# A change to a kernel

A Trainium2 kernel in raw Bass. Each change is traced through the code before it is run; then its result is given, and at the end why.

## The inputs

The reference program's inputs, by name, type and shape:

~~~text
x: float32 [3125, 256]
src: int32 [53125]
dst: int32 [53125]
edge_attr_10: float32 [53125, 10]
edge_attr_4: float32 [53125, 4]
edge_attr_64: float32 [53125, 64]
L0_gnn_W1l: float32 [512, 256]
L0_gnn_b1: float32 [512]
L0_gnn_W1r: float32 [512, 256]
L0_gnn_W2l: float32 [256, 512]
L0_gnn_b2: float32 [256]
L0_gnn_W2r: float32 [256, 512]
L1_gnn_W1: float32 [256, 576]
L1_gnn_b1: float32 [256]
L1_gnn_W2: float32 [256, 256]
L1_gnn_b2: float32 [256]
L1_gnn_W_ih: float32 [768, 256]
L1_gnn_b_ih: float32 [768]
L1_gnn_W_hh: float32 [768, 256]
L1_gnn_b_hh: float32 [768]
L2_gnn_eps: float32 [1]
L2_gnn_W1: float32 [256, 512]
L2_gnn_b1: float32 [512]
L2_gnn_W2: float32 [512, 256]
L2_gnn_b2: float32 [256]
L2_gnn_gamma: float32 [256]
L2_gnn_beta: float32 [256]
L3_gnn_w_00_0: float32 [64, 64]
L3_gnn_w_11_0: float32 [64, 64]
L3_gnn_w_01_1: float32 [64, 64]
L3_gnn_w_10_1: float32 [64, 64]
L3_gnn_fc_w1: float32 [10, 64]
L3_gnn_fc_w2: float32 [64, 1]
~~~

## The kernel

This version passes the check below. Parts that the changes do not touch are left out, as marked.

~~~python
from contextlib import ExitStack
import concourse.bass as bass
from concourse import mybir
F32 = mybir.dt.float32
I32 = mybir.dt.int32
ALU = mybir.AluOpType
ACT = mybir.ActivationFunctionType
AX = mybir.AxisListType
ds = bass.ds
P = 128
N_NODES = 3125
N_EDGES = 53125
D = 256
H = 512
MUL = 64
ED = 64
RAD = 10
NT = -(-N_NODES // P)
NP = NT * P
LAST = N_NODES - (NT - 1) * P
GT = 8
RING = 2 * GT
TURNS = -(-N_EDGES // (P * RING))
ET = TURNS * RING
EP = ET * P
NG = ET // GT
WIN = P
ROWS = NP + P
AW = D + 1
SLOT = 520
QAT = 260
# ... lines 32 to 37 stand in the diff
BNC = 125
EPS = 1e-5
SILU_NORM = 1.679177
ALPHA = (2.0 * MUL) ** -0.5
COEF = ALPHA * SILU_NORM / 8.0 / 4.0
PLAIN, GRU, ANG = range(3)
def gnn_program(nc, t_in, out):
    ctx = ExitStack()
    with ctx:
        def sb(name, shape, dt=F32):
            return ctx.enter_context(nc.sbuf_tensor(name, shape, dt))
        def sem(name):
            return ctx.enter_context(nc.semaphore(name))
# ... lines 51 to 63 left out
        iota_row = sb("iota_row", [P, 2 * P])
        iota_p = sb("iota_p", [P, 1])
        dump = sb("dump", [P, 1])
        lower = sb("lower", [P, P])
# ... lines 68 to 70 left out
        src_f = sb("src_f", [P, ET])
        dst_f = sb("dst_f", [P, ET])
        dup = sb("dup", [P, ET])
        sidx_src = sb("sidx_src", [P, ET], I32)
        rel = sb("rel", [P, ET])
        sidx_dst = rel[:, :].bitcast(I32)
# ... lines 77 to 80 left out
        rows_a = rows_f[:, :].bitcast(I32)
        rows_b = sb("rows_b", [P, 2 * GT * P], I32)
# ... lines 83 to 90 left out
        glo_i = sb("glo_i", [P, NG], I32)
# ... lines 92 to 97 left out
        agg = sb("agg", [P, (NT + 1) * AW])
        ring = sb("ring", [P, RING * SLOT])
# ... lines 100 to 102 left out
        eq = eq_f[:, :].rearrange("p (s k n) -> p s k n", s=EQS, k=4)
        wide = sb("wide", [P, 2, AW])
        shift = sb("shift", [P, 2, 2 * P])
        qwin = sb("qwin", [P, 2, D])
        onehot_t = sb("onehot_t", [P, 2, P])
        ea = sb("ea", [ED, 2, GT * P])
        coef_f = sb("coef_f", [P, ET * 4])
        coef = coef_f[:, :].rearrange("p (t k) -> p t k", k=4)
        radial = dup
        spare = eq_f[:, 0:ET]
        dup_col = sb("dup_col", [P, RING])
# ... lines 114 to 122 left out
        wb = sb("wb", [P, 272])
        bnst = qwin[:, :, :].rearrange("p a b -> p (a b)")[:, 0:12 * (N_NODES // BNC)].rearrange(
            "p (c b s) -> p c b s", c=2, s=6)
# ... lines 126 to 133 stand in the diff
        def tmp(j, a, b):
            return ring[:, j * TMP + a:j * TMP + b]
        s_const = sem("s_const")
        s_const_v = sem("s_const_v")
        s_load = sem("s_load")
# ... lines 139 to 142 left out
        s_rows = [sem(f"s_rows{h}") for h in range(2)]
        s_rows_d = [sem(f"s_rows_d{h}") for h in range(2)]
        s_rows_w = [sem(f"s_rows_w{h}") for h in range(2)]
        s_ea = [sem(f"s_ea{h}") for h in range(2)]
        s_qwin = [sem(f"s_qwin{h}") for h in range(2)]
        s_deq = sem("s_deq")
        s_dcnt = sem("s_dcnt")
        s_dcol = sem("s_dcol")
        s_sidx = sem("s_sidx")
        s_rad_m = sem("s_rad_m")
# ... lines 153 to 158 stand in the diff
        s_q = [sem(f"s_q{k}") for k in range(RING)]
        s_eq = sem("s_eq")
        s_sum = sem("s_sum")
        s_out = sem("s_out")
        s_wide = sem("s_wide")
        s_shift = sem("s_shift")
        s_shifted = sem("s_shifted")
        s_added = sem("s_added")
# ... lines 167 to 182 left out
        s_ready = sem("s_ready")
# ... lines 184 to 189 left out
        s_tr = sem("s_tr")
        s_trc = sem("s_trc")
# ... lines 192 to 196 left out
        s_st = [sem(f"s_st{j}") for j in range(NB)]
# ... lines 198 to 201 left out
        s_fin = sem("s_fin")
        s_waited = {e.engine: sem(f"s_waited{n}") for n, e in enumerate((nc.gpsimd, nc.vector, nc.sync))}
        s_end = sem("s_end")
        def done(q, i, j):
            return NB + NT * q + NB * i + j + 1
        def freed(q, i, j):
            return NT * q + NB * i + j + 1
        def tile(q, i, v):
            return RING + ET * q + RING * i + v + 1
        def group(q, i, h):
            return 2 + NG * q + 2 * i + h + 1
# ... lines 213 to 218 left out
        def waited(eng):
            eng.sem_inc(s_waited[eng.engine], 1)
        NODE_TURNS = (0, NTURNS)
        EDGE_TURNS = (0, TURNS)
        HEAD_TURNS = (0, TURNS - 1)
        DST_PASSES = {0: 0, 1: 1, 3: 2, 4: 3}
        TABLES = {0: table0, 1: table1, 2: table_p, 3: table3, 4: table4}
        LOADS = 16 * 5
        def stored(turns):
            return 16 + 16 * turns
        def rows_row(edge_list, t):
            return edge_list[0:1, ds(t * P, GT * P)].to_broadcast([P, GT * P])
# ... lines 231 to 234 left out
        def _(sp):
# ... lines 236 to 238 left out
            for c in range(NTURNS):
                sp.dma_start(x[:, c * NB * D:(c + 1) * NB * D].rearrange("p (k d) -> p k d", d=D),
                             t_in["x"].rearrange("(k p) d -> p k d", p=P)[:, c * NB:(c + 1) * NB, :]).then_inc(s_st[c], 16)
            sp.dma_start(fc1[:, :], t_in["fc_w1"]).then_inc(s_load, 16)
            sp.dma_start(fc2[:, :], t_in["fc_w2"]).then_inc(s_load, 16)
# ... lines 244 to 248 left out
            def store_h(q, table):
                with sp.Fori(*NODE_TURNS) as i:
                    for j in range(NB):
# ... lines 252 to 271 stand in the diff
                for h in range(2):
                    sp.dma_start(rows_a[:, h * GT * P:(h + 1) * GT * P],
# ... lines 274 to 302 stand in the diff
            sp.dma_start(wb[:, 0:256], t_in["L0_b2"].to_broadcast([P, D])).then_inc(s_w, 16)
            sp.dma_start(wb[:, 256:260], t_in["L0_b1"]).then_inc(s_w, 16)
            dst_pass(0)
            with sp.Fori(*NODE_TURNS) as i:
                for j in range(NB):
                    sp.wait_ge(s_a2, done(0, i, j))
                    sp.dma_start(table1[node(i, j, P), :], tmp(j, 256, 512)).then_inc(s_st[j], 16)
            sp.wait_ge(s_v[4], done(0, NTURNS - 1, NB - 1))
            sp.dma_start(wt[:, 0:1024], t_in["L1_w1ab"]).then_inc(s_w, 16)
            sp.dma_start(wb[:, 0:256], t_in["L1_b1"].to_broadcast([P, D])).then_inc(s_w, 16)
# ... lines 313 to 328 left out
            def gru_half(i, h):
                half = slice(h * GT * P, (h + 1) * GT * P)
# ... lines 331 to 452 left out
                def turn(i, last=False):
                    for h in range(2):
                        pool.wait_ge(s_gidx, (NG + 1) * p + 2 * i + h + 2)
                        for v in range(GT * h, GT * h + GT):
                            if scatters:
                                scatter(p, i, v)
                            if not (last and h):
                                gather(p, i, v + GT, second)
# ... lines 461 to 501 left out
        def _(act):
# ... lines 503 to 508 left out
            def ln_out(q, i, j, store, users=()):
                if j == 0:
                    act.wait_ge(s_lnmv, done(q, i, NB - 1))
                    nc.scalar.activation(std[:, :], mv[:, :, 1], ACT.Sqrt, bias=eps[:, 0:1]).then_inc(s_sd, 1)
                    act.wait_ge(s_lnrs, NTURNS * q + i + 1)
                act.wait_ge(s_lnc, done(q, i, j))
                if store:
                    act.wait_ge(s_st[j], stored(store[0] + i))
                for s, n in users:
                    act.wait_ge(s, n)
                nc.scalar.activation(tmp(j, 256, 512), tmp(j, 0, 256), ACT.Copy,
                                     scale=rstd[:, j:j + 1]).then_inc(s_h, 1)
# ... lines 521 to 555 stand in the diff
                    act.wait_ge(s_tr, done(1, i, j))
                    nc.scalar.copy(tmp(j, 1024, 1280), bank[j][:, 0:256]).then_inc(s_trc2, 1)
                for j in range(NB):
# ... lines 559 to 563 left out
                for j in range(NB):
                    act.wait_ge(s_m2, done(0, i, j))
                    act.wait_ge(s_st[j], stored(NTURNS + i))
                    nc.scalar.copy(tmp(j, 256, 512), bank[j][:, 0:256]).then_inc(s_a2, 1)
# ... lines 568 to 653 left out
        def _(pe):
# ... lines 655 to 669 left out
            pe.matmul(bank[7][:, 256:256 + 2 * NG], ones[0:NG, :], gdiag[:, :, :].rearrange("p a b -> p (a b)"),
                      start=True, stop=True).then_inc(s_grp_pe, 1)
            with pe.Fori(*NODE_TURNS) as i:
                for j in range(NB):
# ... lines 674 to 709 stand in the diff
                pe.wait_ge(s_ready, p + 1)
# ... lines 711 to 735 stand in the diff
                for j in range(NB):
                    pe.wait_ge(s_v[1], done(0, i, j))
                    pe.wait_ge(s_a2, freed(0, i, j))
                    pe.wait_ge(s_v[2], freed(0, i, j))
                    transposes(j, 0).then_inc(s_tr, 1)
# ... lines 741 to 875 left out
        def _(dve):
# ... lines 877 to 882 left out
            for s in (s_lnst, s_lnmv, s_lnc, s_trc, *s_v[1:8]):
                dve.sem_inc(s, NB)
            dve.sem_inc(s_zadd, RING)
# ... lines 886 to 892 stand in the diff
            V.tensor_scalar(lower[:, :], iota_row[:, 0:P], iota_p[:, 0:1], None, ALU.is_lt).then_inc(s_const_v, 1)
            dve.wait_ge(s_load, LOADS)
            V.tensor_copy(src_f[:, :], src_i[:, :])
            V.tensor_copy(dst_f[:, :], dst_i[:, :]).then_inc(s_cast, 1)
# ... lines 897 to 901 left out
            V.tensor_reduce(gmc[:, 0:1], bank[7][0:NG, 0:P], AX.X, ALU.min).then_inc(s_grp, 1)
            V.tensor_reduce(gmc[:, 1:2], bank[7][0:NG, P:2 * P], AX.X, ALU.max).then_inc(s_grp, 1)
# ... lines 904 to 920 left out
            def ln(q, i, first=None):
# ... lines 922 to 935 left out
                dve.wait_ge(s_sd, NTURNS * q + i + 1)
                V.reciprocal(rstd[:, :], std[:, :]).then_inc(s_lnrs, 1)
            for j in range(NB):
                dve.wait_ge(s_st[j], 16)
            with dve.Fori(*NODE_TURNS) as i:
                ln(0, i)
# ... lines 942 to 986 stand in the diff
            def indices(p, k, sidx, second, last):
                i, h = k
                if sidx is not None:
                    V.tensor_copy(scatter_idx[:, h, :], sidx[:, ds(RING * i + GT * h, GT)])
# ... lines 991 to 995 left out
                else:
                    dve.wait_ge(s_sum, tile(DST_PASSES[p], i, GT * h - 1))
                if second:
                    V.tensor_copy(gather_idx2[:, 1 - h, :], dst_i[:, ds(RING * i + GT * h + GT, GT)])
                V.tensor_copy(gather_idx[:, 1 - h, :], src_i[:, ds(RING * i + GT * h + GT, GT)]).then_inc(s_gidx, 1)
            def first_indices(second):
# ... lines 1002 to 1063 stand in the diff
            deg = agg[:, 0:NT * AW].rearrange("p (k w) -> p k w", w=AW)[:, :, D:AW].rearrange("p k w -> p (k w)")
            V.tensor_scalar(inv_deg[:, :], deg, 1.0, None, ALU.max).then_inc(s_wx, 1)
            dve.wait_ge(s_wx, 1)
# ... lines 1067 to 1069 left out
            with dve.Fori(*NODE_TURNS) as i:
                for j in range(NB):
                    dve.wait_ge(s_tr, freed(1, i, j))
                    V.tensor_scalar(tmp(j, 0, 256), agg[:, ds((NB * i + j) * AW, D)], inv_deg[:, ds(NB * i + j, 1)], None,
                                    ALU.mult).then_inc(s_v[1], 1)
# ... lines 1075 to 1087 left out
            with dve.Fori(*NODE_TURNS) as i:
# ... lines 1089 to 1094 left out
                def first(j):
# ... lines 1096 to 1111 left out
                def window(i, v):
                    h, u = v // GT, v % GT
                    if u == 0:
                        dve.wait_ge(s_rows_w[h], 16 * (i + 1))
                    dve.wait_ge(s_eap, tile(0, i, v - 2))
                    V.tensor_scalar(onehot_t[:, v % 2, :], rows_a[:, v * P:v * P + P], gbp[:, ds(2 * i + h, 1)], None,
                                    ALU.is_equal).then_inc(s_eqt, 1)
                def turn(i, last=False):
                    for h in range(2):
                        dve.wait_ge(s_go_src, tile(0, i, GT * h - GT + 1))
                        indices(2, (i, h), sidx_src, not is_local, last and h == 1)
                        dve.wait_ge(s_rows[h], 16 * (TURNS + i + 1))
                        for u in range(GT):
                            v = GT * h + u
                            if is_local and u == 0:
                                window(i, v)
                            if is_local and u + 1 < GT:
                                window(i, v + 1)
                            dve.wait_ge(s_gsum, tile(0, i, v - EQS))
                            V.tensor_scalar(eq[:, v % EQS, 0, :], rows_b[:, v * P:v * P + P], src_f[:, ds(RING * i + v, 1)],
                                            None, ALU.is_equal).then_inc(s_geq, 1)
                            dve.wait_ge(s_eap, tile(0, i, v))
                            dve.wait_ge(s_g[v], 16 * (2 * TURNS + i + 1))
                            V.tensor_tensor(z[:, v % EQS, 0:D], bank[v % 4][:, 0:D], slot(v, 0, D), ALU.add
                                            ).then_inc(s_zadd if is_local else s_zadd0, 1)
                            if not is_local:
                                dve.wait_ge(s_q[v], 16 * (i + 1))
                                dve.wait_ge(s_zadd0, tile(0, i, v))
                                V.tensor_tensor(z[:, v % EQS, 0:D], z[:, v % EQS, 0:D], slot(v, QAT, QAT + D), ALU.add
                                                ).then_inc(s_zadd, 1)
# ... lines 1142 to 1212 left out
            with dve.Fori(*NODE_TURNS) as i:
# ... lines 1214 to 1219 left out
                for j in range(NB):
                    dve.wait_ge(s_tr, done(5, i, j))
                    V.tensor_tensor(x[:, node(i, j, D)], x[:, node(i, j, D)], bank[j][:, 0:256], ALU.add).then_inc(s_v[2], 1)
                def first(j):
                    dve.wait_ge(s_v[2], done(3, i, j))
                ln(3, i, first)
            for j in range(NB):
                dve.wait_ge(s_st[j], stored(NTURNS * 5))
            make_ready(4)
# ... lines 1229 to 1239 stand in the diff
    from concourse.bass_utils import run_bass_kernel_spmd
    def get(name):
        return np.asarray(inputs[name])
    def padded(a, n, value=0):
        more = np.full((n - a.shape[0],) + a.shape[1:], value, a.dtype)
        return np.concatenate([a, more], 0)
    def chunks(w):
        k, n = w.shape
# ... lines 1248 to 1259 stand in the diff
        "x": padded(get("x"), NP),
        "src_cols": np.ascontiguousarray(src.reshape(ET, P).T),
        "dst_cols": np.ascontiguousarray(dst.reshape(ET, P).T),
# ... lines 1263 to 1269 stand in the diff
        "L0_w2lr": chunks(np.concatenate([get("L0_gnn_W2l").T, get("L0_gnn_W2r").T], 1)),
        "L0_b1": column(get("L0_gnn_b1")),
        "L0_b2": get("L0_gnn_b2").reshape(1, D),
        "L1_w1ab": chunks(np.concatenate([w1[0:D], w1[D:2 * D]], 1)),
# ... lines 1274 to 1283 left out
        "L2_b1": column(get("L2_gnn_b1")),
        "L2_b2": column(get("L2_gnn_b2")),
        "L2_gamma": column(get("L2_gnn_gamma")),
# ... lines 1287 to 1294 stand in the diff
    for name, a in arrays.items():
        t_in[name] = nc.dram_tensor(f"in_{name}", a.shape, mybir.dt.from_np(a.dtype), kind="ExternalInput").ap()
    out = nc.dram_tensor("out", (N_NODES, D), F32, kind="ExternalOutput").ap()
# ... lines 1298 to 1300 left out
~~~

## The check

Each version is built for the chip and then run in the instruction-level simulator with its race detector on. The run must end, and the outputs must be finite and agree with the reference within bounds. A version can fail by a data race, a semaphore race, a deadlock, NaN or inf, wrong values, a read of memory that it has not written, or a refusal by the build. The simulator fills memory that was never written with NaN and refuses most reads of bytes that still belong to an earlier tile.

## Change 1, to the kernel above

~~~diff
--- before.py
+++ after.py
@@ -32,6 +32,7 @@
 NB = 5
 NTURNS = NT // NB
 TMP = RING * SLOT // NB
+GRP = GT * P
 EQS = 4
 OUTS = 8
 ZEROS = 4
@@ -126,8 +127,11 @@
         bnmv = sb("bnmv", [P, 2, 2])
         bncol = sb("bncol", [P, 3, 2])
         w1c = sb("w1c", [ED, D])
-        fc1 = sb("fc1", [RAD, MUL])
-        fc2 = sb("fc2", [MUL, 1])
+        fc1 = sb("fc1", [2 * RAD, 2 * MUL])
+        fc2 = sb("fc2", [2 * MUL, 2])
+        silu = z[:, :, :].rearrange("p a b -> p (a b)")[:, 0:GRP]
+        recv_now = sb("recv_now", [P, 2, GT])
+        coef_now = sb("coef_now", [P, 2, 4 * GT])
         bank = [ctx.enter_context(nc.psum_tensor(f"bank{b}", [P, 512], F32)) for b in range(8)]
         def slot(s, a, b):
             return ring[:, s * SLOT + a:s * SLOT + b]
@@ -153,6 +157,10 @@
         s_rad_a = sem("s_rad_a")
         s_rad_o = sem("s_rad_o")
         s_rad = sem("s_rad")
+        s_recv = sem("s_recv")
+        s_coefs = sem("s_coefs")
+        s_weigh = sem("s_weigh")
+        s_msg = sem("s_msg")
         s_coef = sem("s_coef")
         s_gidx = sem("s_gidx")
         s_g = [sem(f"s_g{k}") for k in range(RING)]
@@ -252,20 +260,6 @@
                         sp.wait_ge(s_h, done(q[0], i, j))
                         sp.dma_start(table[node(i, j, P), :], tmp(j, 256, 512)).then_inc(s_st[j], 16)
             store_h((0,), table0)
-            for h in range(2):
-                sp.dma_start(rows_b[:, h * GT * P:(h + 1) * GT * P], rows_row(t_in["src_row"], GT * h)).then_inc(s_rows[h], 16)
-            with sp.Fori(*HEAD_TURNS) as i:
-                for h in range(2):
-                    sp.wait_ge(s_deq, RING * i + GT * (h + 1))
-                    sp.dma_start(rows_b[:, h * GT * P:(h + 1) * GT * P],
-                                 rows_row(t_in["src_row"], RING * i + RING + GT * h)).then_inc(s_rows[h], 16)
-            for h in range(2):
-                sp.dma_start(ea[0:RAD, h, :], t_in["edge_attr_10"][:, h * GT * P:(h + 1) * GT * P]).then_inc(s_ea[h], 16)
-            with sp.Fori(*HEAD_TURNS) as i:
-                for h in range(2):
-                    sp.wait_ge(s_rad_m, group(0, i, h))
-                    sp.dma_start(ea[0:RAD, h, :],
-                                 t_in["edge_attr_10"][:, ds((RING * i + RING + GT * h) * P, GT * P)]).then_inc(s_ea[h], 16)
             sp.wait_ge(s_local, 1)
             local = sp.value_load(local_i[0:1, 0:1], min_val=0, max_val=1)
             with sp.If(local == 0):
@@ -274,29 +268,52 @@
                                  rows_row(t_in["dst_row"], GT * h)).then_inc(s_rows_d[h], 16)
                 with sp.Fori(*HEAD_TURNS) as i:
                     for h in range(2):
-                        sp.wait_ge(s_deq, ET + RING * i + GT * (h + 1))
+                        sp.wait_ge(s_deq, RING * i + GT * (h + 1))
                         sp.dma_start(rows_a[:, h * GT * P:(h + 1) * GT * P],
                                      rows_row(t_in["dst_row"], RING * i + RING + GT * h)).then_inc(s_rows_d[h], 16)
             with sp.Else():
                 sp.nop()
+            def rows_of(p, i, h, general):
+                half, t = slice(h * GT * P, (h + 1) * GT * P), RING * i + GT * h
+                if general:
+                    sp.dma_start(rows_a[:, half], rows_row(t_in["dst_row"], t)).then_inc(s_rows_d[h], 16)
+                if p == 0:
+                    sp.dma_start(rows_b[:, half], rows_row(t_in["src_row"], t)).then_inc(s_rows[h], 16)
+                if p == 1:
+                    sp.dma_start(ea[0:2 * RAD, h, 0:GRP // 2],
+                                 t_in["edge_attr_10"][:, ds(t * (P // 2), GRP // 2)]).then_inc(s_ea[h], 16)
+            def dst_loads(p, general):
+                d = DST_PASSES[p]
+                for h in range(2):
+                    rows_of(p, 0, h, general)
+                if not general and p > 1:
+                    return
+                with sp.Fori(1, TURNS) as i:
+                    for h in range(2):
+                        if general:
+                            sp.wait_ge(s_eq, ET * d + RING * i + GT * (h + 1) - RING)
+                            waited(sp)
+                        if p == 0:
+                            sp.wait_ge(s_deq, ET * int(general) + RING * i + GT * (h + 1) - RING)
+                            waited(sp)
+                        if p == 1:
+                            sp.wait_ge(s_rad_m, group(0, i, h - 2))
+                            waited(sp)
+                        rows_of(p, i, h, general)
             def dst_pass(p):
                 d = DST_PASSES[p]
+                sp.wait_ge(s_ready, p + 1)
                 with sp.If(local == 0):
-                    sp.wait_ge(s_ready, p + 1)
-                    for h in range(2):
-                        sp.dma_start(rows_a[:, h * GT * P:(h + 1) * GT * P],
-                                     rows_row(t_in["dst_row"], GT * h)).then_inc(s_rows_d[h], 16)
-                    with sp.Fori(*HEAD_TURNS) as i:
-                        for h in range(2):
-                            sp.wait_ge(s_eq, ET * d + RING * i + GT * (h + 1))
-                            sp.dma_start(rows_a[:, h * GT * P:(h + 1) * GT * P],
-                                         rows_row(t_in["dst_row"], RING * i + RING + GT * h)).then_inc(s_rows_d[h], 16)
+                    dst_loads(p, True)
                     for c in range(2):
                         sp.wait_ge(s_chain_dst[c], chain_base(d) + 16 * (ET // 2))
                     sp.dma_start(agg[:, 0:NT * AW].rearrange("p (k w) -> p k w", w=AW),
                                  sums_dst[0].rearrange("(k p) w -> p k w", p=P)[:, 0:NT, :]).then_inc(s_agg_dst, 16)
                 with sp.Else():
-                    sp.nop()
+                    if p < 2:
+                        dst_loads(p, False)
+                    else:
+                        sp.nop()
             sp.dma_start(wt[:, 0:1024], t_in["L0_w1l"]).then_inc(s_w, 16)
             sp.dma_start(wt[:, 1024:2048], t_in["L0_w1r"]).then_inc(s_w, 16)
             sp.dma_start(wt[:, 2048:4096], t_in["L0_w2lr"]).then_inc(s_w, 16)
@@ -521,35 +538,55 @@
             with act.Fori(*NODE_TURNS) as i:
                 for j in range(NB):
                     ln_out(0, i, j, (0,), [(s_tr, freed(0, i, j))])
-            silu = [ring[0:MUL, h * GT * P:(h + 1) * GT * P] for h in range(2)]
-            for j in range(NB):
-                act.wait_ge(s_st[j], stored(NTURNS))
-            act.wait_ge(s_tr, done(0, NTURNS - 1, NB - 1))
-            with act.Fori(*EDGE_TURNS) as i:
-                for h in range(2):
-                    act.wait_ge(s_rad_m, group(0, i, h))
-                    act.wait_ge(s_rad_o, group(0, i, h - 2))
-                    for b in range(2):
-                        mm = nc.scalar.activation(silu[h][:, 512 * b:512 * b + 512], bank[2 * h + b][0:MUL, :],
-                                                  ACT.Silu, scale=RAD ** -0.5)
-                    mm.then_inc(s_rad_a, 1)
             act.wait_ge(s_local, 1)
             local = act.value_load(local_i[0:1, 0:1], min_val=0, max_val=1)
+            def weigh(i, v):
+                act.wait_ge(s_g[v], 16 * (4 * TURNS + i + 1))
+                nc.scalar.activation(slot(v, 0, D), slot(v, 0, D), ACT.Copy,
+                                     scale=coef_now[:, v // GT, 4 * (v % GT):4 * (v % GT) + 1]).then_inc(s_weigh, 1)
+            def radial_hidden(i, h, first_bank):
+                act.wait_ge(s_rad_m, group(0, i, h))
+                act.wait_ge(s_rad_o, group(0, i, h - 2))
+                nc.scalar.activation(silu[:, h * 512:h * 512 + 512], bank[first_bank + h][:, :], ACT.Silu,
+                                     scale=RAD ** -0.5).then_inc(s_rad_a, 1)
             def dst_pass(p):
                 d = DST_PASSES[p]
                 w = D if p == 4 else AW
                 with act.If(local == 0):
                     with act.Fori(*EDGE_TURNS) as i:
                         for v in range(RING):
+                            if p == 4 and v % 2 == 0:
+                                if v % GT == 0:
+                                    act.wait_ge(s_coefs, group(0, i, v // GT))
+                                weigh(i, v)
+                                weigh(i, v + 1)
                             act.wait_ge(s_sum, tile(d, i, v))
                             act.wait_ge(s_go_dst, tile(d, i, v - OUTS + 2))
                             nc.scalar.copy(outs[:, v % OUTS, 0:w], bank[v % 4][:, 0:w]).then_inc(s_out, 1)
+                            if p == 1 and v % GT == 1:
+                                radial_hidden(i, v // GT, 4)
                 with act.Else():
-                    with act.Fori(*EDGE_TURNS) as i:
+                    def window(i, h):
+                        act.wait_ge(s_sum, tile(d, i, GT * h + GT - 1))
+                        act.wait_ge(s_shifted, group(d, i, h - 2))
+                        nc.scalar.copy(wide[:, h % 2, 0:w], bank[4 + h % 2][:, 0:w]).then_inc(s_wide, 1)
+                    def turn(i, first=False):
                         for h in range(2):
-                            act.wait_ge(s_sum, tile(d, i, GT * h + GT - 1))
-                            act.wait_ge(s_shifted, group(d, i, h - 2))
-                            nc.scalar.copy(wide[:, h, 0:w], bank[4 + h][:, 0:w]).then_inc(s_wide, 1)
+                            if p == 4:
+                                act.wait_ge(s_coefs, group(0, i, h))
+                                for u in range(GT):
+                                    weigh(i, GT * h + u)
+                                    if u == 2 and not (first and h == 0):
+                                        window(i, h - 1)
+                            else:
+                                if p == 1:
+                                    radial_hidden(i, h, 0)
+                                window(i, h)
+                    turn(0, True)
+                    with act.Fori(1, TURNS) as i:
+                        turn(i)
+                    if p == 4:
+                        window(TURNS - 1, 1)
             dst_pass(0)
             with act.Fori(*NODE_TURNS) as i:
                 for j in range(NB):
@@ -674,36 +711,29 @@
                     pe.wait_ge(s_h, done(0, i, j))
                     pe.wait_ge(s_trc, freed(0, i, j))
                     transposes(j, 256).then_inc(s_tr, 1)
-            pe.wait_ge(s_load, LOADS)
-            pe.wait_ge(s_trc, done(0, NTURNS - 1, NB - 1))
-            with pe.Fori(*EDGE_TURNS) as i:
-                for h in range(2):
-                    pe.wait_ge(s_ea[h], 16 * (i + 1))
-                    pe.wait_ge(s_rad_a, group(0, i, h - 2))
-                    for b in range(2):
-                        mm = pe.matmul(bank[2 * h + b][0:MUL, :], fc1[:, :], ea[0:RAD, h, 512 * b:512 * b + 512],
-                                       start=True, stop=True)
-                    mm.then_inc(s_rad_m, 1)
-                    pe.wait_ge(s_rad_a, group(0, i, h))
-                    pe.wait_ge(s_rad, group(0, i, h - 2))
-                    for u in range(GT):
-                        mm = pe.matmul(bank[4 + h][:, u:u + 1], ring[0:MUL, h * GT * P + u * P:h * GT * P + u * P + P],
-                                       fc2[:, :], start=True, stop=True)
-                    mm.then_inc(s_rad_o, 1)
             pe.wait_ge(s_local, 1)
             local = pe.value_load(local_i[0:1, 0:1], min_val=0, max_val=1)
-            def products(p, v, to, start, stop):
-                m = eq[:, v % EQS, :, :]
-                if p != 4:
-                    return pe.matmul(to[:, 0:AW], m[:, 0, :], slot(v, 0, AW), start=start, stop=stop)
-                pe.matmul(to[:, 0:D], m[:, 0, :], slot(v, 0, D), start=start, stop=False, skip_group_check=True)
-                vec = to[:, MUL:D].rearrange("p (o m) -> p m o", m=3)
-                for k in range(3):
-                    pe.matmul(to[:, 0:MUL], m[:, k + 1, :], slot(v, D + k * MUL, D + (k + 1) * MUL),
-                              start=False, stop=False, skip_group_check=True)
-                    mm = pe.matmul(vec[:, k, :], m[:, k + 1, :], slot(v, D + 3 * MUL, D + 4 * MUL),
-                                   start=False, stop=stop and k == 2, skip_group_check=True)
-                return mm
+            def product(p, i, v, to, start, stop):
+                d = DST_PASSES[p]
+                if p == 4:
+                    pe.wait_ge(s_msg, 3 * RING * i + 6 * (v // 2) + v % 2 + 5)
+                else:
+                    pe.wait_ge(s_g[v], 16 * (TURNS * p + i + 1))
+                pe.wait_ge(s_eq, ET * d + RING * i + v + 1)
+                w = D if p == 4 else AW
+                pe.matmul(to[:, 0:w], eq[:, v % EQS, 0, :], slot(v, 0, w), start=start, stop=stop).then_inc(s_sum, 1)
+            def radial_first(i, h, first_bank):
+                pe.wait_ge(s_ea[h], 16 * (i + 1))
+                pe.wait_ge(s_rad_a, group(0, i, h - 2))
+                pe.matmul(bank[first_bank + h][:, :], fc1[:, :], ea[0:2 * RAD, h, 0:GRP // 2],
+                          start=True, stop=True).then_inc(s_rad_m, 1)
+            def radial_second(i, h, first_bank):
+                pe.wait_ge(s_rad_a, group(0, i, h))
+                pe.wait_ge(s_rad, group(0, i, h - 2))
+                for u in range(GT // 2):
+                    mm = pe.matmul(bank[first_bank + 2 + h][:, 2 * u:2 * u + 2],
+                                   silu[:, h * 512 + u * P:h * 512 + u * P + P], fc2[:, :], start=True, stop=True)
+                mm.then_inc(s_rad_o, 1)
             def dst_pass(p):
                 d = DST_PASSES[p]
                 w = D if p == 4 else AW
@@ -711,25 +741,35 @@
                 with pe.If(local == 0):
                     with pe.Fori(*EDGE_TURNS) as i:
                         for v in range(RING):
-                            pe.wait_ge(s_g[v], 16 * (TURNS * p + i + 1))
-                            pe.wait_ge(s_eq, ET * d + RING * i + v + 1)
+                            if p == 1 and v % GT == 0:
+                                radial_first(i, v // GT, 4)
                             pe.wait_ge(s_out, tile(d, i, v - 4))
-                            products(p, v, bank[v % 4], True, True).then_inc(s_sum, 1)
+                            product(p, i, v, bank[v % 4], True, True)
+                            if p == 1 and v % GT == 5:
+                                radial_second(i, v // GT, 4)
                 with pe.Else():
-                    with pe.Fori(*EDGE_TURNS) as i:
+                    def shift_window(i, h):
+                        pe.wait_ge(s_wide, group(d, i, h))
+                        pe.wait_ge(s_shift, group(d, i, h))
+                        pe.wait_ge(s_added, group(d, i, h - 1))
+                        for b in range(2):
+                            mm = pe.matmul(bank[6 + b][:, 0:w], shift[:, h % 2, b * P:b * P + P], wide[:, h % 2, 0:w],
+                                           start=True, stop=True)
+                        mm.then_inc(s_shifted, 1)
+                    def turn(i, first=False):
                         for h in range(2):
+                            if p == 1:
+                                radial_first(i, h, 0)
                             for u in range(GT):
-                                v = GT * h + u
-                                pe.wait_ge(s_g[v], 16 * (TURNS * p + i + 1))
-                                pe.wait_ge(s_eq, ET * d + RING * i + v + 1)
-                                products(p, v, bank[4 + h], u == 0, u == GT - 1).then_inc(s_sum, 1)
-                            pe.wait_ge(s_wide, group(d, i, h))
-                            pe.wait_ge(s_shift, group(d, i, h))
-                            pe.wait_ge(s_added, group(d, i, h - 1))
-                            for b in range(2):
-                                mm = pe.matmul(bank[6 + b][:, 0:w], shift[:, h, b * P:b * P + P], wide[:, h, 0:w],
-                                               start=True, stop=True)
-                            mm.then_inc(s_shifted, 1)
+                                product(p, i, GT * h + u, bank[4 + h], u == 0, u == GT - 1)
+                                if u == GT // 2 - 1 and not (first and h == 0):
+                                    shift_window(i, h - 1)
+                                if u == 5 and p == 1:
+                                    radial_second(i, h, 0)
+                    turn(0, True)
+                    with pe.Fori(1, TURNS) as i:
+                        turn(i)
+                    shift_window(TURNS - 1, 1)
             dst_pass(0)
             pe.wait_ge(s_w, 16 * 6)
             with pe.Fori(*NODE_TURNS) as i:
@@ -886,7 +926,7 @@
             dve.sem_inc(s_zadd0, RING)
             dve.sem_inc(s_dcnt, RING)
             dve.sem_inc(s_dcol, 1)
-            for s in (s_rad, s_shift, s_added):
+            for s in (s_rad, s_shift, s_added, s_coefs):
                 dve.sem_inc(s, 2)
             dve.wait_ge(s_const, 3)
             V.tensor_scalar(ident[:, :], iota_row[:, 0:P], iota_p[:, 0:1], None, ALU.is_equal)
@@ -942,45 +982,45 @@
                 for j in range(NB):
                     dve.wait_ge(s_tr, done(0, i, j))
                     V.tensor_copy(hT_at(i, j), pair(bank[j][:, 0:256])).then_inc(s_trc, 1)
-            def duplicates(q, rows, signals, column, idx_f, sidx):
-                with dve.Fori(*EDGE_TURNS) as i:
-                    for h in range(2):
-                        dve.wait_ge(signals[h], 16 * (i + 1))
-                        for b in range(0, GT, 4):
-                            for v in range(GT * h + b, GT * h + b + 4):
-                                dve.wait_ge(s_dcnt, tile(q, i, v - EQS))
-                                V.tensor_scalar(eq[:, v % EQS, 0, :], rows[:, v * P:v * P + P],
-                                                idx_f[:, ds(RING * i + v, 1)], None, ALU.is_equal).then_inc(s_deq, 1)
-                            for v in range(GT * h + b, GT * h + b + 4):
-                                dve.wait_ge(s_deq, ET * q + RING * i + v + 1)
-                                if v == 0:
-                                    dve.wait_ge(s_dcol, TURNS * q + i + 1)
-                                V.tensor_tensor_reduce(eq[:, v % EQS, 1, :], eq[:, v % EQS, 0, :], lower[:, :], 1.0, 0.0,
-                                                       ALU.mult, ALU.add, column[:, v:v + 1]).then_inc(s_dcnt, 1)
-                    dve.wait_ge(s_dcnt, tile(q, i, RING - 1))
-                    V.tensor_copy(dup[:, ds(RING * i, RING)], column[:, :]).then_inc(s_dcol, 1)
+            def dup_matrix(q, i, v, rows, idx_f):
+                dve.wait_ge(s_dcnt, tile(q, i, v - EQS))
+                V.tensor_scalar(eq[:, v % EQS, 2, :], rows[:, v * P:v * P + P], idx_f[:, ds(RING * i + v, 1)], None,
+                                ALU.is_equal).then_inc(s_deq, 1)
+            def dup_count(q, i, v):
+                dve.wait_ge(s_deq, ET * q + RING * i + v + 1)
+                if v == 0:
+                    dve.wait_ge(s_dcol, TURNS * q + i + 1)
+                V.tensor_tensor_reduce(eq[:, v % EQS, 3, :], eq[:, v % EQS, 2, :], lower[:, :], 1.0, 0.0,
+                                       ALU.mult, ALU.add, dup_col[:, v:v + 1]).then_inc(s_dcnt, 1)
+                if v == RING - 1:
+                    dve.wait_ge(s_dcnt, tile(q, i, v))
+                    V.tensor_copy(dup[:, ds(RING * i, RING)], dup_col[:, :]).then_inc(s_dcol, 1)
+            def dup_end(q, before, idx_f, sidx):
                 dve.wait_ge(s_dcol, TURNS * (q + 1) + 1)
                 V.tensor_scalar(dup[:, :], dup[:, :], 0.5, None, ALU.is_gt).then_inc(s_sidx, 1)
                 V.tensor_scalar(spare, idx_f[:, :], -1.0, dump[:, 0:1], ALU.mult, ALU.add).then_inc(s_sidx, 1)
-                dve.wait_ge(s_sidx, 4 * q + 2)
+                dve.wait_ge(s_sidx, before + 2)
                 V.tensor_tensor(spare, spare, dup[:, :], ALU.mult).then_inc(s_sidx, 1)
-                dve.wait_ge(s_sidx, 4 * q + 3)
+                dve.wait_ge(s_sidx, before + 3)
                 V.tensor_tensor(sidx, spare, idx_f[:, :], ALU.add).then_inc(s_sidx, 1)
-            duplicates(0, rows_b, s_rows, dup_col, src_f, sidx_src[:, :])
-            with dve.Fori(*EDGE_TURNS) as i:
-                for h in range(2):
-                    dve.wait_ge(s_rad_o, group(0, i, h))
-                    V.tensor_copy(radial[:, ds(RING * i + GT * h, GT)], bank[4 + h][:, 0:GT]).then_inc(s_rad, 1)
-            dve.wait_ge(s_rad, group(0, TURNS - 1, 1))
-            V.scalar_tensor_tensor(coef[:, :, :], coef[:, :, :], COEF, radial[:, :].unsqueeze(2).to_broadcast([P, ET, 4]),
-                                   ALU.mult, ALU.mult).then_inc(s_coef, 1)
+                dve.wait_ge(s_sidx, before + 4)
+            def duplicates_dst():
+                with dve.Fori(*EDGE_TURNS) as i:
+                    for h in range(2):
+                        dve.wait_ge(s_rows_d[h], 16 * (i + 1))
+                        for v in range(GT * h, GT * h + GT):
+                            dup_matrix(0, i, v, rows_a, dst_f)
+                            dup_count(0, i, v)
+                dup_end(0, 0, dst_f, sidx_dst)
             local = dve.value_load(local_i[0:1, 0:1], min_val=0, max_val=1)
             with dve.If(local == 0):
-                duplicates(1, rows_a, s_rows_d, dup_col, dst_f, sidx_dst)
+                duplicates_dst()
             with dve.Else():
                 V.tensor_tensor(rel[:, :].rearrange("p (g u) -> p g u", u=GT), grouped,
                                 gbase[:, 0, :].unsqueeze(2).to_broadcast([P, NG, GT]), ALU.subtract).then_inc(s_sidx, 1)
             def make_ready(p):
+                if p == 2:
+                    V.memset(z[:, :, D:AW], 1.0)
                 if p < 4:
                     V.memset(ring[:, :].rearrange("p (s w) -> p s w", w=SLOT)[:, :, D:D + 1], 1.0)
                 V.memset(agg[:, :], 0.0).then_inc(s_ready, 1)
@@ -1002,62 +1042,115 @@
                 if second:
                     V.tensor_copy(gather_idx2[:, 0, :], dst_i[:, 0:GT])
                 V.tensor_copy(gather_idx[:, 0, :], src_i[:, 0:GT]).then_inc(s_gidx, 1)
-            def matrices(p, i, v, row, col):
-                t = RING * i + v
-                if p != 4:
-                    return V.tensor_scalar(eq[:, v % EQS, 0, :], row, col[:, ds(t, 1)], None, ALU.is_equal)
-                for k in range(4):
-                    mm = V.tensor_scalar(eq[:, v % EQS, k, :], row, col[:, ds(t, 1)],
-                                         coef_f[:, ds(t * 4 + k, 1)], ALU.is_equal, ALU.mult)
-                return mm
+            def messages(i, v):
+                for m in range(3):
+                    for w in (v, v + 1):
+                        if m == 0:
+                            dve.wait_ge(s_weigh, RING * i + w + 1)
+                        else:
+                            dve.wait_ge(s_msg, 3 * RING * i + 6 * (v // 2) + 2 * (m - 1) + w % 2 + 1)
+                        waited(dve)
+                        part = slot(w, D, 2 * D).rearrange("p (b o) -> p b o", o=MUL)[:, m:4:3 - m, :]
+                        into = slot(w, 0, D).rearrange("p (b o) -> p b o", o=MUL)[:, 0:m + 2:m + 1, :]
+                        k = 4 * (w % GT) + m + 1
+                        V.scalar_tensor_tensor(into, part, coef_now[:, w // GT, k:k + 1], into,
+                                               ALU.mult, ALU.add).then_inc(s_msg, 1)
             def dst_pass(p):
                 d = DST_PASSES[p]
                 w = D if p == 4 else AW
                 dve.wait_ge(s_ready, p + 1)
-                if p == 0:
-                    dve.wait_ge(s_coef, 1)
+                def extra_tile(i, v, general):
+                    if p == 0:
+                        if v % GT == 0:
+                            dve.wait_ge(s_rows[v // GT], 16 * (i + 1))
+                        dup_matrix(int(general), i, v, rows_b, src_f)
+                        if v % GT:
+                            dup_count(int(general), i, v - 1)
+                        if v % GT == GT - 1:
+                            dup_count(int(general), i, v)
+                def extra_group(i, h, first_bank):
+                    if p == 1:
+                        dve.wait_ge(s_rad_o, group(0, i, h))
+                        V.tensor_copy(radial[:, ds(RING * i + GT * h, GT)].rearrange("p (b u) -> p u b", b=2),
+                                      bank[first_bank + 2 + h][:, 0:GT].rearrange("p (u b) -> p u b", b=2)).then_inc(s_rad, 1)
+                def receivers(i, h, of):
+                    if p == 4:
+                        V.tensor_copy(coef_now[:, h, :], coef_f[:, ds((RING * i + GT * h) * 4, GT * 4)]).then_inc(s_coefs, 1)
+                    V.tensor_copy(recv_now[:, h, :], of[:, ds(RING * i + GT * h, GT)]).then_inc(s_recv, 1)
+                    dve.wait_ge(s_recv, NG * d + 2 * i + h + 1)
+                    if p == 4:
+                        dve.wait_ge(s_coefs, group(0, i, h))
                 with dve.If(local == 0):
-                    dve.wait_ge(s_sidx, 8)
+                    dve.wait_ge(s_sidx, 4)
                     first_indices(False)
                     def turn(i, last=False):
                         for h in range(2):
                             dve.wait_ge(s_go_dst, tile(d, i, GT * h - GT + 1))
                             indices(p, (i, h), sidx_dst, False, last and h == 1)
+                            receivers(i, h, dst_f)
                             dve.wait_ge(s_rows_d[h], 16 * (TURNS * (d + 1) + i + 1))
                             for v in range(GT * h, GT * h + GT):
                                 dve.wait_ge(s_sum, tile(d, i, v - EQS))
-                                matrices(p, i, v, rows_a[:, v * P:v * P + P], dst_f).then_inc(s_eq, 1)
+                                V.tensor_scalar(eq[:, v % EQS, 0, :], rows_a[:, v * P:v * P + P],
+                                                recv_now[:, h, v % GT:v % GT + 1], None, ALU.is_equal).then_inc(s_eq, 1)
+                                extra_tile(i, v, True)
+                                if p == 4 and v % 2:
+                                    messages(i, v - 1)
+                            extra_group(i, h, 4)
                     with dve.Fori(*HEAD_TURNS) as i:
                         turn(i)
                     turn(TURNS - 1, True)
+                    if p == 0:
+                        dup_end(1, 4, src_f, sidx_src[:, :])
                 with dve.Else():
-                    dve.wait_ge(s_sidx, 5)
+                    dve.wait_ge(s_sidx, 1)
                     first_indices(False)
-                    def turn(i, last=False):
+                    def add_window(i, h):
+                        low = dve.value_load(glo_i[0:1, ds(2 * i + h, 1)], min_val=0, max_val=NT - 1)
+                        dve.wait_ge(s_shifted, group(d, i, h))
+                        dve.wait_ge(s_added, group(d, i, h - 1))
+                        for b in range(2):
+                            at = agg[:, ds((low + b) * AW, w)]
+                            mm = V.tensor_tensor(at, at, bank[6 + b][:, 0:w], ALU.add)
+                        mm.then_inc(s_added, 1)
+                    def turn(i, first=False, last=False):
                         for h in range(2):
                             g = 2 * i + h
                             indices(p, (i, h), None, False, last and h == 1)
+                            receivers(i, h, rel)
                             V.tensor_scalar(shift[:, h, :], iota_row[:, :], goff[:, ds(g, 1)], None,
                                             ALU.is_equal).then_inc(s_shift, 1)
                             for v in range(GT * h, GT * h + GT):
                                 dve.wait_ge(s_sum, tile(d, i, v - EQS))
-                                matrices(p, i, v, iota_row[:, 0:P], rel).then_inc(s_eq, 1)
-                            low = dve.value_load(glo_i[0:1, ds(g, 1)], min_val=0, max_val=NT - 1)
-                            dve.wait_ge(s_shifted, group(d, i, h))
-                            dve.wait_ge(s_added, group(d, i, h - 1))
-                            for b in range(2):
-                                at = agg[:, ds((low + b) * AW, w)]
-                                mm = V.tensor_tensor(at, at, bank[6 + b][:, 0:w], ALU.add)
-                            mm.then_inc(s_added, 1)
-                    with dve.Fori(*HEAD_TURNS) as i:
+                                V.tensor_scalar(eq[:, v % EQS, 0, :], iota_row[:, 0:P],
+                                                recv_now[:, h, v % GT:v % GT + 1], None, ALU.is_equal).then_inc(s_eq, 1)
+                                extra_tile(i, v, False)
+                                if p == 4 and v % 2:
+                                    messages(i, v - 1)
+                            if not (first and h == 0):
+                                add_window(i, h - 1)
+                            extra_group(i, h, 0)
+                    turn(0, first=True)
+                    with dve.Fori(1, TURNS - 1) as i:
                         turn(i)
-                    turn(TURNS - 1, True)
+                    turn(TURNS - 1, last=True)
+                    add_window(TURNS - 1, 1)
+                    if p == 0:
+                        dup_end(0, 1, src_f, sidx_src[:, :])
+                if p == 1:
+                    dve.wait_ge(s_rad, group(0, TURNS - 1, 1))
+                    V.scalar_tensor_tensor(coef[:, :, :], coef[:, :, :], COEF,
+                                           radial[:, :].unsqueeze(2).to_broadcast([P, ET, 4]),
+                                           ALU.mult, ALU.mult).then_inc(s_coef, 1)
+                    dve.wait_ge(s_coef, 1)
                 dve.wait_ge(s_sum, tile(d, TURNS - 1, RING - 1))
                 with dve.If(local == 0):
                     dve.wait_ge(s_agg2_dst, 16 * (d + 1))
                 with dve.Else():
                     dve.wait_ge(s_added, group(d, TURNS - 1, 1))
                 dve.nop().then_inc(s_phase, 1)
+            for j in range(NB):
+                dve.wait_ge(s_st[j], stored(NTURNS))
             make_ready(0)
             dst_pass(0)
             dve.wait_ge(s_phase, 1)
@@ -1229,11 +1322,13 @@
             dst_pass(4)
             dve.wait_ge(s_phase, 5)
             for c in range(NTURNS):
-                part = slice(c * NB, (c + 1) * NB)
-                V.tensor_tensor(x[:, c * NB * D:(c + 1) * NB * D].rearrange("p (k d) -> p k d", d=D),
-                                x[:, c * NB * D:(c + 1) * NB * D].rearrange("p (k d) -> p k d", d=D),
-                                agg[:, 0:NT * AW].rearrange("p (k w) -> p k w", w=AW)[:, part, 0:D],
-                                ALU.add).then_inc(s_fin, 1)
+                to = x[:, c * NB * D:(c + 1) * NB * D].rearrange("p (k d) -> p k d", d=D)
+                of = agg[:, c * NB * AW:(c + 1) * NB * AW].rearrange("p (k w) -> p k w", w=AW)
+                V.tensor_tensor(to[:, :, 0:MUL], to[:, :, 0:MUL], of[:, :, 0:MUL], ALU.add)
+                for m in range(3):
+                    vec = to[:, :, MUL + m:D:3]
+                    mm = V.tensor_tensor(vec, vec, of[:, :, MUL + m * MUL:2 * MUL + m * MUL], ALU.add)
+                mm.then_inc(s_fin, 1)
 def kernel(**inputs):
     import numpy as np
     import concourse.bacc as bacc
@@ -1248,12 +1343,17 @@
         return np.ascontiguousarray(w.reshape(k // P, P, n).transpose(1, 0, 2).reshape(P, -1))
     def column(b):
         return np.ascontiguousarray(b.reshape(-1, P).T)
+    def twice(w):
+        both = np.zeros((2 * w.shape[0], 2 * w.shape[1]), w.dtype)
+        both[:w.shape[0], :w.shape[1]] = w
+        both[w.shape[0]:, w.shape[1]:] = w
+        return both
     src, dst = (padded(get(n), EP, N_NODES) for n in ("src", "dst"))
     w1 = get("L1_gnn_W1").T
     w4 = np.zeros((D, 2 * D), np.float32)
     w4[0:MUL, 0:MUL] = get("L3_gnn_w_00_0")
     for m in range(3):
-        w4[MUL + m::3, MUL + m:D:3] = get("L3_gnn_w_10_1")
+        w4[MUL + m::3, MUL + m * MUL:2 * MUL + m * MUL] = get("L3_gnn_w_10_1")
         w4[MUL + m::3, D + m * MUL:D + (m + 1) * MUL] = get("L3_gnn_w_11_0")
     w4[0:MUL, D + 3 * MUL:] = get("L3_gnn_w_01_1")
     arrays = {
@@ -1263,7 +1363,8 @@
         "src_row": src.reshape(1, EP),
         "dst_row": dst.reshape(1, EP),
         "edge_attr_4": np.ascontiguousarray(padded(get("edge_attr_4"), EP).reshape(ET, P, 4).transpose(1, 0, 2)),
-        "edge_attr_10": np.ascontiguousarray(padded(get("edge_attr_10"), EP).T),
+        "edge_attr_10": np.ascontiguousarray(
+            padded(get("edge_attr_10"), EP).reshape(NG, 2, GRP // 2, RAD).transpose(1, 3, 0, 2).reshape(2 * RAD, EP // 2)),
         "edge_attr_64": np.ascontiguousarray(padded(get("edge_attr_64"), EP).T),
         "L0_w1l": chunks(get("L0_gnn_W1l").T),
         "L0_w1r": chunks(get("L0_gnn_W1r").T),
@@ -1287,8 +1388,8 @@
         "L2_beta": column(get("L2_gnn_beta")),
         "L2_eps": get("L2_gnn_eps").reshape(1, 1),
         "L3_w": chunks(w4),
-        "fc_w1": get("L3_gnn_fc_w1"),
-        "fc_w2": get("L3_gnn_fc_w2"),
+        "fc_w1": twice(get("L3_gnn_fc_w1")),
+        "fc_w2": twice(get("L3_gnn_fc_w2")),
     }
     nc = bacc.Bacc("TRN2", target_bir_lowering=False, num_devices=1)
     t_in = {}
~~~

### Trace

Step 1. Hunks in order.
- `GRP` = 1024.
- `fc1` becomes [20,128] and `fc2` [128,2]. `silu` becomes a view of `z`. `recv_now` and `coef_now` are new.
- New semaphores are `s_recv`, `s_coefs`, `s_weigh`, `s_msg`.
- SP: source rows load in pass 0, `ea` in pass 1, and `s_ready` is waited outside the If.
- ACT: `weigh`, `radial_hidden`, delayed windows in pass 4.
- PE: one `product` per tile, radial matmuls in pass 1, `shift_window` delayed by one group.
- DVE: source duplicates move into pass 0, `messages` into pass 4, `add_window` is delayed, and `coef` is made after pass 1.
- The final add and the host arrays change layout.

Step 2. Constants: TURNS = 26, ET = 416, NG = 52, NT = 25. `group(q,i,h)` is 2+52q+2i+h+1, and `s_coefs` now starts at 2. Its first copy makes 3 = group(0,0,0) and its last makes 54 = group(0,25,1). `s_recv` has no start value and is waited at NG*d+2i+h+1, which is 1 for the first group; d = 0..3 over passes 0, 1, 3, 4. The counts agree.

Step 3. Radial layout. The host array is reshaped (52,2,512,10) to (20, 52*512). Group g starts at column 512g, and the load uses t*64 with t = 8g, which is the same. `fc1` block-diagonal gives a [128,512] output, exactly one 2 KiB bank. `radial_second` uses K=128, N=2 and writes columns 2u:2u+2 for u = 0..3. Edge b*512+u*128+p is tile 4b+u, and the copy maps (u b) to (b u). Each matmul starts its own group. The Trainium skill's PSUM page says `first_mm` clears bits, not data, so the earlier columns survive.

Step 4. Is `silu` inside `z`, and is `z` repaired? The declaration of `z` is left out; its uses and the memset of D:AW suggest four slots of 257, so 1028 columns hold 1024. The silu data overwrites the ones columns at 256, 513 and 770. `if p == 2: V.memset(z[:, :, D:AW], 1.0)` restores them before `s_ready`. Its WAR against PE closes by the wait for `s_rad` of the last group, which follows `s_rad_o`.

Step 5. Radial order in pass 1, local branch. PE writes banks 0/1 for g after `s_rad_a` of g-2; ACT writes silu half h after `s_rad_o` of g-2; PE writes banks 2/3 after `s_rad` of g-2. Windows use 4/5 and shifts 6/7. At u=3 PE waits for `s_wide` of g-1. ACT issues hidden(g-1), window(g-1), hidden(g), so this is met, and at u=5 hidden(g) follows. No circular wait arises. In the general branch, banks 4 to 7 are free of the products in 0 to 3.

Step 6. SP counts. For i=1, h=0 the source row load waits `s_deq` >= 8, the matrices of turn 0's half. With i=25, h=1 it is 400, all of turn 24. In general mode 416 is added, matching `dup_matrix(int(general), ...)`. `ea` for i=1, h=0 waits group(0,1,-2) = 3, the first radial matmul past a start value of 2; the start line is left out, but ACT's unchanged group(0,i,h) scheme agrees.

Step 7. Removed waits. PE loses `s_load`, and `s_trc` of the last tile. DVE waits `s_load` at `LOADS` and copies all those banks before `s_ready`, which PE waits. ACT's waits on `s_st` protected silu in the ring, no longer there; DVE now waits `stored(NTURNS)` = 96 before the ring memset.

Step 8. Delayed windows, groups g=0,1,2. DVE writes shift[h] for g=2 after `add_window(0)` at the end of g=1, which waited `s_shifted` of 0. PE starts bank 4 again at g=2 after `shift_window(0)` in g=1 waited `s_wide`. `wide` is rewritten after `s_shifted` of g-2. Banks 6/7 are rewritten after `s_added` of g-1. The last window is drained by the trailing calls on PE and DVE, and by ACT's trailing call in pass 4. For h=0, h-1 = -1 picks slot 1 through `h % 2`, and the `glo_i` index 2i-1 is at least 1 because the first is skipped.

Step 9. Messages. One pair yields 6 increments, a turn 48 = 3*RING. For v=0, m=0,1,2 give `s_msg` 1, 3, 5; product 0 waits 5 and product 1 waits 6. For v=15, i=25: 1200+42+1+5 = 1248, the last. Slices: m=0 reads blocks 0,3 into 0,1; m=1 reads 1,3 into 0,2; m=2 reads 2,3 into 0,3. With `w4` this is w_11 into the scalar and w_01 into vector m, each times coefficient m+1, and `weigh` applies coefficient 0. The final add scatters block m to MUL+m with step 3, 64 values each. The numbers agree with the old form.

Step 10. Can pass 4 lock? ACT issues weigh 0,1,2 then window(g-1), needing the last product of g-1. DVE has already issued the messages of g-1, so PE gets there. DVE's eq v=4 needs product 0, whose messages follow eq 1. `coef_now` half h is overwritten after all products up to g-2, so after its ACT and DVE readers.

Step 11. Duplicates in pass 0. Matrix uses k=2 and count k=3, apart from PE's k=0. Matrix v waits count v-4; counts run 0..7, 8..15 with none missed. Local `s_sidx` ends at 1+4 = 5, general at 8, as before.

Step 12. `dup_end` writes `spare`, which is `eq_f[:, 0:416]` and so contains eq[:,0,0,:], the operand of product v=12. Is that product finished? In the local branch `add_window(TURNS - 1, 1)` stands before it and waits `s_shifted`, issued after product 15 and `s_wide`; closed. In the general branch the last wait is `s_sum` at v=15-4=11, then `dup_end(1, 4, ...)` with only `s_dcol`. The wait for product 15 comes after it. Nothing printed orders DVE's write after PE's read of product 12, so that branch has a data race.

Step 13. Which branch runs depends on `local_i`, whose computation is left out, and on the inputs. 53125 = 17*3125. Were receivers ordered with 17 edges each, 1024 edges would cover about 61 nodes, inside WIN = 128. The change also tunes mainly the local branch. Receivers in random order would take the general branch.

Step 14. Space grows by roughly 0.6 KiB; the total cannot be formed. The `coef_now` scalars are [P,1] SBUF operands, legal for ACT and DVE.

Step 15. The only fault found is Step 12's race, reached only in the general branch. On the local branch the riskiest access is the same `spare` write, closed by `dve.wait_ge(s_shifted, group(d, i, h))` in the final `add_window`. The forecast is a pass on locally ordered receivers, with a data race as the main alternative.

Verdict before the run: it passes the check (chance of passing: 62 in 100).

### Result

The version passed the check.

## Why change 1 passed

A near version failed with a data race:

~~~text
RaceCondition: Single-core race (core 0)
WRITE(ring) without proper synchronization with prior op READ(ring) that updates s_st0 to 96, but this WRITE only waited on s_st0 >= 80. The prior op is SDMA packets on HWDGE queue of SP (qSPDynamicHW) engines 0,1,2,3,4,5,6,7,8,9,10,11,12,13,14,15 (#36 on engine 0).
Prior Instruction I-85 :  SP DMACopy out=[dt.float32@table0_set:R[SP_tmp_83][[256, 128], [1, 256]], R64[SP_bcreg1_lo:SP_bcreg1_hi]] in=[dt.float32@ring_set+256:[[8320, 128], [1, 256]], R64[SP_bcreg1_lo:SP_bcreg1_hi]] queue=qSPDynamicHW mode=Copy oob_is_err=True cce_op=AluOpType.bypass single_packet=False ant_dge_precooked=True  update:S[s_st0]+=16
[cut]
~~~

From that version to this one:

~~~diff
--- before.py
+++ after.py
@@ -1150,4 +1150,6 @@
                     dve.wait_ge(s_added, group(d, TURNS - 1, 1))
                 dve.nop().then_inc(s_phase, 1)
+            for j in range(NB):
+                dve.wait_ge(s_st[j], stored(NTURNS))
             make_ready(0)
             dst_pass(0)
~~~

The change was most likely to break at the ring memset in `make_ready(0)`. SP stores h from `tmp(j, 256, 512)` to `table0` and adds 16 to `s_st[j]` per store. With `TMP` = 1664 and `SLOT` = 520, the memset of column `D` in each slot hits ring columns 256, 5456 and 7016, inside the sources for j = 0, 3 and 4.

In the passing kernel ACT waited `stored(NTURNS)` = 16 + 16*5 = 96 before the radial loop. That order reached DVE through `s_rad_a`, `s_rad_o` and the DVE wait on `s_rad_o`, ahead of `make_ready(0)`. The change removes that loop and puts `dve.wait_ge(s_st[j], stored(NTURNS))` directly before the memset.

The near version lacks only that wait. Its message names the DMA reading `ring_set+256` into `table0_set`, with `s_st0` going to 96, and a ring write that had waited only for 80. The value 80 fits ACT's last `stored(store[0] + i)` at i = 4. The writing instruction is cut from the message; it is likely this memset.

The rule comes from the message and the DMA skill page: bytes a DMA reads are free for a compute engine to write once its full semaphore increment has arrived.

On a chip. No chip run of this version is shown, and a pass in the simulator leaves that open.

The trace in hindsight. Step 7 decided it: DVE waits for 96 before the ring memset. It did not say that the removed ACT waits had also protected that memset through the radial chain, and Step 15 named the `spare` write as riskiest instead.

Step 4 rests on the left-out declaration of `z`, Step 10's general branch on lines left out of `indices`, and Step 13 on a guess about receiver order. Step 12's general-branch race stands in this version as printed: the last `s_sum` wait covers tile 11 while `spare` overlays tile 12's matrix. No printed result shows that branch run, so the pass leaves it open. The radial and message counts recount correctly.

To carry over. When a change removes a loop whose waits also ordered later work on another engine, look for DMAs still reading a buffer that engine next writes, and check that it now waits for their full final count.
